# A change to a kernel

A Trainium2 kernel in Tile for eight cores. Each change is traced through the code before it is run; then its result is given, and at the end why.

## The inputs

From the reference program:

~~~python
kernel_name = 'mk_adj_preln_d1_adj_r2_1bc152'
_drawn_inputs = setup_float32
def setup_float32(seed: int=0):
    np.random.seed(seed)
    _w = jnp.asarray
    def _rec_inputs():
        import jax
        import jax.numpy as jnp
        _gk = jax.random.key(0)
        x = -0.0002928 + 1 * jax.random.normal(jax.random.fold_in(_gk, 1), (4096, 256), jnp.float32)
        _w = (1.0 + jnp.arange(4096, dtype=jnp.float32)) ** (-0.5)
        _w = _w / _w.mean()
        _pij = jnp.clip(0.00195312 * _w[:, None] * _w[None, :], 0.0, 1.0)
        _a = jax.random.uniform(jax.random.fold_in(_gk, 2), (4096, 4096)) < _pij
        _a = jnp.logical_or(_a, jnp.swapaxes(_a, -1, -2))
        _a = jnp.logical_or(_a, jnp.eye(4096, dtype=bool))
        _af = _a.astype(jnp.float32)
        _af = _af * jax.random.uniform(jax.random.fold_in(_gk, 3), (4096, 4096), jnp.float32, 0.05, 5.41998)
        adj = _af
        return (x, adj)
    x, adj = _rec_inputs()
    def _L0_gnn_setup():
        import jax, jax.numpy as jnp
        import numpy as np
        N = 4096
        D = 256
        key = jax.random.key(0)
        ks = jax.random.split(key, 6)
        s = 1.0 / np.sqrt(D)
        return {'x': jax.random.normal(ks[0], (N, D), jnp.float32), 'spatial_encoding': jax.random.normal(ks[1], (N, N), jnp.float32), 'edge_encoding': jax.random.normal(ks[2], (N, N), jnp.float32), 'Wq': jax.random.normal(ks[3], (D, D), jnp.float32) * s, 'bq': jnp.zeros((D,), jnp.float32), 'Wk': jax.random.normal(ks[4], (D, D), jnp.float32) * s, 'bk': jnp.zeros((D,), jnp.float32), 'Wv': jax.random.normal(ks[5], (D, D), jnp.float32) * s, 'bv': jnp.zeros((D,), jnp.float32)}
    _L0_gnn_all = _L0_gnn_setup()
    _L0_gnn_in = {k: v for k, v in _L0_gnn_all.items() if k in ('Wq', 'bq', 'Wk', 'bk', 'Wv', 'bv')}
    del _L0_gnn_all
    return {'x': x, 'adj': adj, 'L0_gnn_Wq': _L0_gnn_in['Wq'], 'L0_gnn_bq': _L0_gnn_in['bq'], 'L0_gnn_Wk': _L0_gnn_in['Wk'], 'L0_gnn_bk': _L0_gnn_in['bk'], 'L0_gnn_Wv': _L0_gnn_in['Wv'], 'L0_gnn_bv': _L0_gnn_in['bv']}
def setup_float32(seed=0):
    import zlib
    import numpy as np
    out = dict(_drawn_inputs(seed))
    spreads = {'L0_gnn_bq': (0.0, 0.71), 'L0_gnn_bk': (0.0, 0.8), 'L0_gnn_bv': (0.0, 0.1)}
    factors = {}
    for name, (base, spread) in spreads.items():
        noise = np.random.default_rng([zlib.crc32(name.encode()), seed]).standard_normal(out[name].shape)
        drawn = base * np.exp(spread * noise) if base else spread * noise
        out[name] = jnp.asarray(drawn.astype(out[name].dtype))
    for name, factor in factors.items():
        out[name] = (out[name] * factor).astype(out[name].dtype)
    return out
def setup_inputs():
    return {k: jnp.asarray(v).astype(jnp.bfloat16) for k, v in setup_float32(0).items()}
~~~

## The kernel

This version passes the check below.

~~~python
import concourse.bass as bass
from concourse import mybir
from concourse.masks import make_identity
F32 = mybir.dt.float32
BF16 = mybir.dt.bfloat16
U32 = mybir.dt.uint32
ALU = mybir.AluOpType
ACTF = mybir.ActivationFunctionType
AX = mybir.AxisListType
ENG = mybir.EngineType
GROUPS = [list(range(8))]
def input_shard_spec():
    return {}
def kernel(tc, ins, outs):
    nc = tc.nc
    x, adj = ins["x"], ins["adj"]
    Wq, bq, Wk = ins["L0_gnn_Wq"], ins["L0_gnn_bq"], ins["L0_gnn_Wk"]
    Wv, bv = ins["L0_gnn_Wv"], ins["L0_gnn_bv"]
    out = outs[0]
    pid_sp = nc.sync.partition_id()
    def after(one, other):
        tc.add_manual_dep(
            one.ins, other.ins.name,
            mybir.DependencyInfo(mybir.DependencyClass.Sync, mybir.DependencyReason.DATA), reason="dma order",
        )
    def behind(one, other):
        tc.add_manual_dep(
            one.ins, other.ins.name,
            mybir.DependencyInfo(mybir.DependencyClass.NoSync, mybir.DependencyReason.SCHED_ONLY), reason="queue order",
        )
    with (
        tc.tile_pool(name="const", bufs=1) as cp,
        tc.tile_pool(name="work", bufs=3) as wp,
        tc.tile_pool(name="psS", bufs=3, space=bass.MemoryType.PSUM) as psS,
        tc.tile_pool(name="psO", bufs=1, space=bass.MemoryType.PSUM) as psO,
        tc.tile_pool(name="psM", bufs=1, space=bass.MemoryType.PSUM) as psM,
        tc.manual_schedule(engines={ENG.PE, ENG.Activation, ENG.DVE, ENG.SP}),
    ):
        def big(name):
            return psS.tile([128, 1024], F32, name=name, tag="s")
        def small(name, shape=(128, 4), dt=F32):
            return psM.tile(list(shape), dt, name=name, tag="m")
        wq_sb = cp.tile([128, 2, 256], BF16, name="wq_sb")
        wk_sb = cp.tile([128, 2, 256], BF16, name="wk_sb")
        nc.scalar.dma_start(out=wq_sb[:], in_=Wq[:, :].rearrange("(h p) d -> p h d", p=128))
        nc.scalar.dma_start(out=wk_sb[:], in_=Wk[:, :].rearrange("(h p) d -> p h d", p=128))
        pid_act = nc.scalar.partition_id()
        xq = cp.tile([128, 2, 2, 256], BF16, name="xq")
        xv = x[:, :].rearrange("(a r b i p) d -> b a i r (p d)", a=4, r=8, b=2, i=32, p=2)
        for b in range(2):
            eng, pid = (nc.sync, pid_sp) if b == 0 else (nc.scalar, pid_act)
            eng.dma_start(
                out=xq[:, b].rearrange("q p d -> q (p d)"),
                in_=xv[b][:, :, bass.ds(pid, 1), :].rearrange("a i r e -> a i (r e)"),
            )
        adj_sb = [cp.tile([128, 4, 1024], BF16, name=f"adj{m}") for m in range(4)]
        av = adj[:, :].rearrange("(m r t j) (a k) -> m t a j r k", m=4, r=8, t=4, j=32, a=4)
        def load_adj(m, t, eng=nc.sync, pid=pid_sp):
            return eng.dma_start(
                out=adj_sb[m][:, t, :],
                in_=av[m, t][:, :, bass.ds(pid, 1), :].rearrange("a j r k -> a j (r k)"),
            )
        wv_sb = cp.tile([128, 2, 256], BF16, name="wv_sb")
        brow = cp.tile([1, 256], BF16, name="brow")
        bvb = cp.tile([128, 256], BF16, name="bvb")
        bvb3 = cp.tile([128, 128], BF16, name="bvb3")
        for t in range(3):
            load_adj(0, t)
        nc.gpsimd.dma_start(out=wv_sb[:], in_=Wv[:, :].rearrange("(h p) d -> p h d", p=128))
        nc.gpsimd.dma_start(out=brow[:], in_=bq[:].rearrange("(o d) -> o d", o=1))
        load_adj(0, 3, nc.gpsimd, nc.gpsimd.partition_id())
        eps = cp.tile([128, 1], F32, name="eps")
        nc.vector.memset(eps[:], 1e-5)
        ones = cp.tile([1, 8], BF16, name="ones")
        nc.vector.memset(ones[:], 1.0)
        junk = cp.tile([128, 2], F32, name="junk")
        nc.scalar.activation(out=junk[:, 0:1], in_=eps[:], func=ACTF.Abs_reciprocal_sqrt)
        zeros = cp.tile([128, 512], BF16, name="zeros")
        nc.vector.memset(zeros[:], 0.0)
        warm = psO.tile([128, 512], F32, name="warm", tag="O")
        def keep_busy(n, cols=512):
            for _ in range(n):
                nc.tensor.matmul(warm[:, 0:cols], lhsT=zeros[:, 0:128], rhs=zeros[:, 0:cols], start=True, stop=True)
        keep_busy(9)
        mr = cp.tile([128, 32], BF16, name="mr")
        nc.gpsimd.memset(mr[:], 0.0)
        ident = cp.tile([128, 128], BF16, name="ident")
        make_identity(nc, ident[:])
        m2i = cp.tile([128, 4], BF16, name="m2i")
        nc.gpsimd.tensor_scalar(out=m2i[:], in0=ident[:, 0:4], scalar1=-2.0, scalar2=None, op0=ALU.mult)
        V_own = cp.tile([128, 4, 2, 129], BF16, name="V_own")
        nc.gpsimd.memset(V_own[:, :, :, 128:129], 1.0)
        def unit(m, h):
            return 2 * (m - 2) + h
        xr = cp.tile([128, 2, 256], BF16, name="xr")
        xr3 = cp.tile([128, 4, 128], BF16, name="xr3")
        hT_own = cp.tile([128, 2, 2, 128, 2], BF16, name="hT_own")
        sts, mvs, rss, hns = [], [], [], []
        for b in range(2):
            sts.append(wp.tile([128, 2, 6], F32, name="st", tag="st", bufs=2))
            mvs.append(wp.tile([128, 2, 2], F32, name="mv", tag="mv", bufs=2))
            rss.append(wp.tile([128, 2], F32, name="rs", tag="rs", bufs=2))
            hns.append(wp.tile([128, 2, 256], BF16, name="hn", tag="hn", bufs=2))
        def ln_stats(b, p):
            nc.vector.bn_stats(out=sts[b][:, p, :], in_=xq[:, b, p, :])
        def ln_std(b):
            for p in range(2):
                nc.vector.bn_aggr(out=mvs[b][:, p, :], in_=sts[b][:, p, :])
            nc.scalar.activation(
                out=rss[b][:], in_=mvs[b][:, :, 1], func=ACTF.Abs_reciprocal_sqrt, bias=eps[:], scale=1.0
            )
        def ln_scale(b):
            for p in range(2):
                nc.vector.tensor_scalar(
                    out=hns[b][:, p, :], in0=xq[:, b, p, :], scalar1=mvs[b][:, p, 0:1], scalar2=rss[b][:, p : p + 1],
                    op0=ALU.subtract, op1=ALU.mult,
                )
        def ln_flip(b, p):
            hps = psS.tile([128, 2, 128], BF16, name="hps", tag="s")
            for dh in range(2):
                nc.tensor.transpose(hps[:, dh, :], hns[b][:, p, 128 * dh : 128 * dh + 128], ident[:])
            return nc.scalar.activation(out=hT_own[:, b, :, :, p], in_=hps[:], func=ACTF.Relu)
        bqc = cp.tile([128, 2], BF16, name="bqc")
        bp = cp.tile([128, 2], F32, name="bp")
        ln_stats(0, 0)
        ln_stats(0, 1)
        ln_std(0)
        ln_scale(0)
        ln_stats(1, 0)
        ln_stats(1, 1)
        ln_flip(0, 0)
        ln_flip(0, 1)
        ln_std(1)
        ln_scale(1)
        A = cp.tile([128, 2, 256], BF16, name="A")
        aps = big("aps")
        for mh in range(2):
            for kh in range(2):
                nc.tensor.matmul(
                    aps[:, 256 * mh : 256 * mh + 256], lhsT=wq_sb[:, kh, 128 * mh : 128 * mh + 128],
                    rhs=wk_sb[:, kh, :], start=(kh == 0), stop=(kh == 1),
                )
        bps = small("bps")
        for h in range(2):
            nc.tensor.matmul(
                bps[:, h : h + 1], lhsT=brow[:, 128 * h : 128 * h + 128], rhs=ones[:, 0:1], start=True, stop=True
            )
        nc.scalar.copy(out=A[:].rearrange("d h e -> d (h e)"), in_=aps[:, 0:512])
        keep_busy(3)
        ln_flip(1, 0)
        last_relu = ln_flip(1, 1)
        wvT = cp.tile([128, 2, 256], BF16, name="wvT")
        wps = psS.tile([128, 2, 256], BF16, name="wps", tag="s")
        for vh in range(2):
            for dh in range(2):
                nc.tensor.transpose(
                    wps[:, dh, 128 * vh : 128 * vh + 128], wv_sb[:, vh, 128 * dh : 128 * dh + 128], ident[:]
                )
        nc.scalar.copy(out=wvT[:], in_=wps[:])
        nc.scalar.activation(out=junk[:, 1:2], in_=rss[1][:, 0:1], func=ACTF.Exp)
        nc.vector.tensor_copy(out=bqc[:], in_=bps[:, 0:2])
        bps2 = small("bps2")
        for eh in range(2):
            for kh in range(2):
                nc.tensor.matmul(
                    bps2[:, eh : eh + 1], lhsT=wk_sb[:, kh, 128 * eh : 128 * eh + 128], rhs=bqc[:, kh : kh + 1],
                    start=(kh == 0), stop=(kh == 1),
                )
        nc.vector.tensor_copy(out=bp[:], in_=bps2[:, 0:2])
        qp = cp.tile([128, 2, 2, 128, 2], BF16, name="qp")
        def q_proj(b):
            qps = big("qps")
            for eh in range(2):
                for dh in range(2):
                    nc.tensor.matmul(
                        qps[:, 256 * eh : 256 * eh + 256], lhsT=A[:, dh, 128 * eh : 128 * eh + 128],
                        rhs=hT_own[:, b, dh].rearrange("d c p -> d (c p)"), start=(dh == 0), stop=(dh == 1),
                    )
            for eh in range(2):
                nc.vector.tensor_scalar(
                    out=qp[:, eh, b].rearrange("e c p -> e (c p)"), in0=qps[:, 256 * eh : 256 * eh + 256],
                    scalar1=bp[:, eh : eh + 1], scalar2=1.0 / 32.0, op0=ALU.add, op1=ALU.mult,
                )
        q_proj(0)
        q_proj(1)
        vps = big("vps")
        for b in range(2):
            for p in range(2):
                for dh in range(2):
                    nc.tensor.matmul(
                        vps[:, 512 * b + 256 * p : 512 * b + 256 * p + 256], lhsT=hT_own[:, b, dh, :, p],
                        rhs=wvT[:, dh, :], start=(dh == 0), stop=(dh == 1),
                    )
        nc.scalar.copy(out=V_own[:, :, :, 0:128], in_=vps[:].rearrange("q (m c v) -> q m c v", m=4, c=2))
        hT = cp.tile([128, 8, 2, 2, 4, 64], BF16, name="hT")
        V = cp.tile([128, 8, 4, 2, 129], BF16, name="V")
        xb = cp.tile([128, 2, 256], F32, name="xb")
        xb3 = cp.tile([128, 4, 128], F32, name="xb3")
        Stile, mxs, Sbs, Ps, PTs, Os = {}, {}, {}, {}, {}, {}
        mps, nps, nm = {}, {}, {}
        def open_group(m):
            if m not in mxs:
                mxs[m] = wp.tile([128, 3, 4], BF16, name="mx", tag="mx", bufs=4)
        def open_sb(m, t):
            if (m, t) not in Sbs:
                Sbs[m, t] = wp.tile([128, 1024], F32, name="sb", tag="sb", bufs=9)
        def qk_bank(m, t, S, rhs, dhs=range(2)):
            c0 = 32 * m + 16 * (t % 2)
            for dh in dhs:
                for a in range(4):
                    nc.tensor.matmul(
                        S[32 * a : 32 * a + 32, :],
                        lhsT=qp[:, dh, t // 2, c0 : c0 + 16, :].rearrange("e c p -> e (c p)"), rhs=rhs(dh, a),
                        start=(dh == 0), stop=(dh == 1), tile_position=(0, 32 * a),
                    )
        pairs = [[(2, 0)], [(3, 0)], [(0, 1), (1, 1)], [(2, 1)], [(3, 1)]]
        banks = {}
        def half_bank(t, b):
            if (t, b) not in banks:
                pair = [p for p in pairs if (t, b) in p]
                if pair:
                    S = big("S2")
                    for i, key in enumerate(pair[0]):
                        banks[key] = S[:, 512 * i : 512 * i + 512]
                elif t == 0:
                    banks[t, b] = psO.tile([128, 512], F32, name="S0", tag="O")[:]
                else:
                    banks[t, b] = small("S1", (128, 512))[:]
            return banks[t, b]
        def qk_half(m, t, b, dhs=range(2)):
            qk_bank(m, t, half_bank(t, b), lambda dh, a: hT[:, :, b, dh, a, :], dhs)
        def add_half(m, t, b):
            open_group(m)
            open_sb(m, t)
            return nc.vector.tensor_tensor_reduce(
                out=Sbs[m, t][:].rearrange("q (r b c) -> q r b c", r=8, b=2)[:, :, b, :],
                in0=banks[t, b].rearrange("q (r c) -> q r c", r=8),
                in1=adj_sb[m][:, t, :].rearrange("q (r b c) -> q r b c", r=8, b=2)[:, :, b, :],
                scale=1.0, scalar=-3.0e38, op0=ALU.add, op1=ALU.max, accum_out=mxs[m][:, 1 + b, t : t + 1],
            )
        def join_halves(m, t0, t1):
            return nc.vector.tensor_tensor(
                out=mxs[m][:, 0, t0:t1], in0=mxs[m][:, 1, t0:t1], in1=mxs[m][:, 2, t0:t1], op=ALU.max
            )
        def qk(m, t):
            Stile[m, t] = big("S")
            for h in range(2):
                qk_bank(
                    m, t, Stile[m, t][:, 512 * h : 512 * h + 512], lambda dh, a: hT[:, 4 * h : 4 * h + 4, :, dh, a, :]
                )
        def add(m, t):
            open_group(m)
            open_sb(m, t)
            nc.vector.tensor_tensor_reduce(
                out=Sbs[m, t][:], in0=Stile[m, t][:], in1=adj_sb[m][:, t, :],
                scale=1.0, scalar=-3.0e38, op0=ALU.add, op1=ALU.max, accum_out=mxs[m][:, 0, t : t + 1],
            )
        Scs, Shs = {}, {}
        queue = []
        def on_pool(op):
            if queue:
                behind(op, queue[-1])
            queue.append(op)
        def copy_out(m, t):
            open_group(m)
            open_sb(m, t)
            Scs[m, t] = wp.tile([128, 1024], F32, name="sc", tag="sc", bufs=3)
            nc.scalar.copy(out=Scs[m, t][:], in_=Stile[m, t][:])
        def sum16(m, t):
            Shs[m, t] = wp.tile([128, 1024], BF16, name="sh", tag="sh", bufs=3)
            on_pool(nc.gpsimd.tensor_tensor(out=Shs[m, t][:], in0=Scs[m, t][:], in1=adj_sb[m][:, t, :], op=ALU.add))
        def sum32(m, t):
            on_pool(nc.gpsimd.tensor_tensor(out=Sbs[m, t][:], in0=Scs[m, t][:], in1=adj_sb[m][:, t, :], op=ALU.add))
        def max16(m, t):
            nc.vector.tensor_scalar(
                out=Shs[m, t][:], in0=Shs[m, t][:], scalar1=0.0, scalar2=-3.0e38, op0=ALU.add, op1=ALU.max,
                accum_out=mxs[m][:, 0, t : t + 1],
            )
        def bias_whole():
            on_pool(nc.gpsimd.tensor_tensor(out=xb[:], in0=xr[:], in1=bvb[:].unsqueeze(1).to_broadcast([128, 2, 256]), op=ALU.add))
        def bias_halves():
            on_pool(nc.gpsimd.tensor_tensor(
                out=xb3[:], in0=xr3[:], in1=bvb3[:].unsqueeze(1).to_broadcast([128, 4, 128]), op=ALU.add
            ))
        def mx_flip(m, t0, t1):
            mps[m, t0] = small("mps", (4, 128))
            nc.tensor.matmul(
                mps[m, t0][0 : t1 - t0], lhsT=mxs[m][:, 0, t0:t1], rhs=ident[:], start=True, stop=True,
                tile_position=(0, 0),
            )
        def mx_fold(m, t0, t1):
            n = t1 - t0
            nc.vector.tensor_reduce(
                out=mr[0:n], in_=mps[m, t0][0:n].rearrange("t (a j) -> t j a", a=4), axis=AX.X, op=ALU.max
            )
        def mx_back(m, t0, t1):
            n = t1 - t0
            nps[m, t0] = small("nps")
            for a in range(4):
                nc.tensor.matmul(
                    nps[m, t0][32 * a : 32 * a + 32, 0:n], lhsT=mr[:], rhs=m2i[:, 0:n],
                    start=True, stop=True, tile_position=(0, 32 * a),
                )
        def mx_out(m, t0, t1):
            nm[m] = nm.get(m) or wp.tile([128, 4], F32, name="nm", tag="nm", bufs=4)
            nc.scalar.copy(out=nm[m][:, t0:t1], in_=nps[m, t0][:, 0 : t1 - t0])
        def expo(m, t):
            Ps[m, t] = wp.tile([128, 1024], BF16, name="P", tag="P", bufs=6)
            nc.scalar.activation(
                out=Ps[m, t][:], in_=Sbs[m, t][:], func=ACTF.Exp, bias=nm[m][:, t : t + 1], scale=2.0
            )
        def flip(m, t):
            if m not in PTs:
                PTs[m] = wp.tile([128, 16, 4, 32], U32, name="PT", tag="PT", bufs=3)
            nc.vector.transpose(
                out=PTs[m][:, :, t, :], in_=Ps[m, t][:].bitcast(U32).rearrange("q (b i) -> q b i", i=32)
            )
        def values(m, ks):
            PTb = PTs[m][:].bitcast(BF16).rearrange("k b t (j p) -> k b t j p", p=2)
            if m not in Os:
                Os[m] = psO.tile([128, 2, 129], F32, name="O", tag="O")
            for k in ks:
                b, r, p = k // 16, (k // 2) % 8, k % 2
                for t in range(4):
                    nc.tensor.matmul(
                        Os[m][32 * t : 32 * t + 32].rearrange("q c v -> q (c v)"), lhsT=PTb[:, 2 * r + b, t, :, p],
                        rhs=V[:, r, 2 * b + p].rearrange("k c v -> k (c v)"),
                        start=(k == 0), stop=(k == 31), tile_position=(0, 32 * t),
                    )
        def values_half(m, h, ks):
            PTb = PTs[m][:].bitcast(BF16).rearrange("k b t (j p) -> k b (t j) p", p=2)
            if (m, h) not in Os:
                pool, tag = (psO, "O") if m == 0 or (m, h) == (2, 0) else (psS, "s")
                Os[m, h] = pool.tile([128, 129], F32, name="Oh", tag=tag)
            for k in ks:
                b, r, p = k // 16, (k // 2) % 8, k % 2
                for c in range(2):
                    nc.tensor.matmul(
                        Os[m, h][64 * c : 64 * c + 64, :], lhsT=PTb[:, 2 * r + b, 64 * h : 64 * h + 64, p],
                        rhs=V[:, r, 2 * b + p, c, :], start=(k == 0), stop=(k == 31), tile_position=(0, 64 * c),
                    )
        every = cp.tile([128, 2, 8, 256], BF16, name="every")
        ob = cp.tile([128, 2, 256], BF16, name="ob")
        ri = cp.tile([128, 6], F32, name="ri")
        every3 = cp.tile([64, 4, 8, 256], BF16, name="every3")
        ob3 = cp.tile([128, 4, 128], BF16, name="ob3")
        def recip(m):
            nc.vector.reciprocal(out=ri[:, 4 + m : 5 + m], in_=Os[m][:, 0, 128:129])
        ots = {}
        def norm(m):
            ot = ots[m] = wp.tile([128, 256], F32, name="ot", tag="ot", bufs=2)
            nc.scalar.activation(
                out=ot[:].rearrange("q (c v) -> q c v", c=2), in_=Os[m][:, :, 0:128], func=ACTF.Copy, scale=ri[:, 4 + m : 5 + m]
            )
        def resid(m):
            on_pool(nc.gpsimd.tensor_tensor(out=ob[:, m], in0=ots[m][:], in1=xb[:, m], op=ALU.add))
        def norm_half(m, h):
            u = unit(m, h)
            nc.vector.reciprocal(out=ri[:, u : u + 1], in_=Os[m, h][:, 128:129])
            return nc.vector.scalar_tensor_tensor(
                out=ob3[:, u, :], in0=Os[m, h][:, 0:128], scalar=ri[:, u : u + 1], in1=xb3[:, u, :],
                op0=ALU.mult, op1=ALU.add,
            )
        with tc.collective(replica_groups=GROUPS, shared_outs=[hT[:], V[:]], sems=5) as cc:
            s = cc.sems
            n, trig = [], []
            for k, (b, d0, d1) in enumerate([(0, 0, 2), (1, 0, 1), (1, 1, 2)]):
                n.append(cc.remote_dma_broadcast_einops(
                    hT[:, :, b, d0:d1].rearrange("d r h a c -> d r (h a c)"),
                    hT_own[:, b, d0:d1].rearrange("d h c p -> d (h c p)"),
                    remote_sem=s[k], repeat="R p f -> S p R f",
                ))
                trig.append(cc.last_trigger)
                cc.wait_inc(s[k], n[k], acquire=[hT[:, :, b, d0:d1]])
            for t in range(4):
                load_adj(1, t) if t else after(load_adj(1, t), last_relu)
            qk_half(0, 1, 0)
            qk_half(0, 2, 0)
            add_half(0, 1, 0)
            qk_half(0, 3, 0)
            v_gate = add_half(0, 2, 0)
            for b in range(2):
                n.append(cc.remote_dma_broadcast_einops(
                    V[:, :, 2 * b : 2 * b + 2].rearrange("d r m c v -> d r (m c v)"),
                    V_own[:, 2 * b : 2 * b + 2].rearrange("d m c v -> d (m c v)"),
                    remote_sem=s[3 + b], repeat="R p f -> S p R f",
                ))
                trig.append(cc.last_trigger)
                after(trig[-1], v_gate)
            qk_half(0, 3, 1, [0])
            qk_half(0, 0, 0)
            add_half(0, 3, 0)
            qk_half(0, 0, 1, [0])
            add_half(0, 0, 0)
            qk_half(0, 1, 1, [0])
            qk_half(0, 3, 1, [1])
            qk_half(0, 1, 1, [1])
            add_half(0, 3, 1)
            qk_half(0, 0, 1, [1])
            qk_half(0, 2, 1, [0])
            qk_half(0, 2, 1, [1])
            add_half(0, 0, 1)
            qk(1, 1)
            add_half(0, 1, 1)
            add_half(0, 2, 1)
            qk(2, 0)
            adj_gate = join_halves(0, 0, 4)
            after(load_adj(2, 0), adj_gate)
            for t in range(1, 4):
                load_adj(2, t)
            nc.sync.dma_start(
                out=xr[:],
                in_=x[0:2048, :].rearrange("(m r q) d -> q m r d", m=2, r=8)[:, :, bass.ds(pid_sp, 1), :].rearrange(
                    "q m r d -> q m (r d)"
                ),
            )
            nc.sync.dma_start(out=bvb[:], in_=bv[:].rearrange("(o d) -> o d", o=1).to_broadcast([128, 256]))
            for t in range(4):
                load_adj(3, t)
            for m in (2, 3):
                for c in range(2):
                    nc.sync.dma_start(
                        out=xr3[64 * c : 64 * c + 64, unit(m, 0) : unit(m, 0) + 2],
                        in_=x[1024 * m : 1024 * m + 1024, :].rearrange(
                            "(r h q) (c d) -> c q r h d", r=8, h=2, c=2
                        )[c][:, bass.ds(pid_sp, 1)].rearrange("q r h d -> q (r h) d"),
                    )
            nc.sync.dma_start(
                out=bvb3[:], in_=bv[:].rearrange("(c o d) -> c o d", c=2, o=1).to_broadcast([2, 64, 128])
            )
            for b in range(2):
                cc.wait_inc(s[3 + b], n[3 + b], acquire=[V[:, :, 2 * b : 2 * b + 2]])
        with tc.collective(replica_groups=GROUPS, shared_outs=[every[:], every3[:]], sems=6) as cc:
            def send(m):
                n = cc.remote_dma_broadcast_einops(
                    every[:, m], ob[:, m], remote_sem=cc.sems[4 + m], repeat="R p f -> S p R f"
                )
                on_pool(cc.last_trigger)
                cc.wait_inc(cc.sems[4 + m], n, acquire=[every[:, m]])
            def send_half(m, h):
                n, u = 0, unit(m, h)
                for c in range(2):
                    n += cc.remote_dma_broadcast_einops(
                        every3[:, u, :, 128 * c : 128 * c + 128], ob3[64 * c : 64 * c + 64, u, :],
                        remote_sem=cc.sems[u], repeat="R p f -> S p R f",
                    )
                on_pool(cc.last_trigger)
                cc.wait_inc(cc.sems[u], n, acquire=[every3[:, u]])
            add(1, 1)
            mx_flip(0, 0, 4)
            qk(1, 2)
            copy_out(2, 0)
            mx_fold(0, 0, 4)
            mx_back(0, 0, 4)
            qk(1, 0)
            add(1, 2)
            mx_out(0, 0, 4)
            expo(0, 0)
            qk(1, 3)
            add(1, 0)
            expo(0, 2)
            qk(3, 0)
            add(1, 3)
            expo(0, 3)
            qk(2, 2)
            copy_out(3, 0)
            flip(0, 2)
            flip(0, 0)
            mx_flip(1, 0, 4)
            qk(2, 1)
            expo(0, 1)
            mx_fold(1, 0, 4)
            flip(0, 3)
            qk(2, 3)
            flip(0, 1)
            sum16(2, 0)
            mx_back(1, 0, 4)
            values(0, range(0, 4))
            add(2, 1)
            mx_out(1, 0, 4)
            expo(1, 3)
            values(0, range(4, 12))
            add(2, 2)
            sum32(2, 0)
            expo(1, 0)
            values(0, range(12, 20))
            max16(2, 0)
            expo(1, 2)
            values(0, range(20, 24))
            add(2, 3)
            values(0, range(24, 28))
            bias_whole()
            expo(1, 1)
            values(0, range(28, 32))
            flip(1, 0)
            qk(3, 1)
            sum16(3, 0)
            flip(1, 2)
            qk(3, 3)
            recip(0)
            flip(1, 3)
            copy_out(3, 1)
            flip(1, 1)
            mx_flip(2, 0, 4)
            norm(0)
            qk(3, 2)
            mx_fold(2, 0, 4)
            sum16(3, 1)
            add(3, 3)
            values(1, range(0, 4))
            add(3, 2)
            mx_back(2, 0, 4)
            values(1, range(4, 8))
            mx_out(2, 0, 4)
            expo(2, 2)
            values(1, range(8, 12))
            resid(0)
            send(0)
            values(1, range(12, 16))
            max16(3, 0)
            expo(2, 3)
            sum32(3, 0)
            values(1, range(16, 20))
            max16(3, 1)
            values(1, range(20, 24))
            flip(2, 2)
            expo(2, 0)
            mx_flip(3, 0, 4)
            values(1, range(24, 28))
            mx_fold(3, 0, 4)
            flip(2, 3)
            values(1, range(28, 32))
            expo(2, 1)
            sum32(3, 1)
            flip(2, 0)
            mx_back(3, 0, 4)
            values_half(2, 1, range(0, 8))
            recip(1)
            values_half(2, 1, range(8, 16))
            mx_out(3, 0, 4)
            norm(1)
            flip(2, 1)
            expo(3, 0)
            values_half(2, 1, range(16, 32))
            resid(1)
            send(1)
            expo(3, 1)
            values_half(2, 0, range(0, 8))
            flip(3, 0)
            bias_halves()
            values_half(2, 0, range(8, 16))
            expo(3, 3)
            values_half(2, 0, range(16, 24))
            flip(3, 1)
            values_half(2, 0, range(24, 32))
            norm_half(2, 1)
            send_half(2, 1)
            expo(3, 2)
            values_half(3, 0, range(0, 8))
            norm_half(2, 0)
            send_half(2, 0)
            values_half(3, 0, range(8, 16))
            flip(3, 3)
            values_half(3, 0, range(16, 24))
            flip(3, 2)
            values_half(3, 0, range(24, 32))
            values_half(3, 1, range(0, 8))
            norm_half(3, 0)
            send_half(3, 0)
            values_half(3, 1, range(8, 32))
            last_norm = norm_half(3, 1)
            send_half(3, 1)
            for m, h in ((0, None), (1, None), (2, 0), (3, 0), (2, 1), (3, 1)):
                if h is None:
                    nc.sync.dma_start(
                        out=out[1024 * m : 1024 * m + 1024, :].rearrange("(r q) d -> q r d", r=8), in_=every[:, m]
                    )
                    continue
                store = nc.sync.dma_start(
                    out=out[1024 * m : 1024 * m + 1024, :].rearrange("(r h q) d -> h q r d", r=8, h=2)[h],
                    in_=every3[:, unit(m, h)],
                )
                if (m, h) in ((3, 0), (2, 1),):
                    after(store, last_norm)
~~~

## The check

Each version is built for the chip and then run in the instruction-level simulator with its race detector on. The run must end, and the outputs must be finite and agree with the reference within bounds. A version can fail by a data race, a semaphore race, a deadlock, NaN or inf, wrong values, a read of memory that it has not written, or a refusal by the build. The simulator fills memory that was never written with NaN and refuses most reads of bytes that still belong to an earlier tile. Tile gives a tile its slot at its first write; tiles of one tag take their slots in the order in which the code first writes them, while other ready work may be reordered; a deadlock over slots is found when the kernel is built.

## Change 1, to the kernel above

~~~diff
--- before.py
+++ after.py
@@ -93,7 +93,9 @@
         def unit(m, h):
             return 2 * (m - 2) + h
         xr = cp.tile([128, 2, 256], BF16, name="xr")
-        xr3 = cp.tile([128, 4, 128], BF16, name="xr3")
+        xr3 = cp.tile([128, 3, 128], BF16, name="xr3")
+        bvb4 = cp.tile([64, 128], BF16, name="bvb4")
+        xr4 = cp.tile([64, 2, 128], BF16, name="xr4")
         hT_own = cp.tile([128, 2, 2, 128, 2], BF16, name="hT_own")
         sts, mvs, rss, hns = [], [], [], []
         for b in range(2):
@@ -195,7 +197,8 @@
         hT = cp.tile([128, 8, 2, 2, 4, 64], BF16, name="hT")
         V = cp.tile([128, 8, 4, 2, 129], BF16, name="V")
         xb = cp.tile([128, 2, 256], F32, name="xb")
-        xb3 = cp.tile([128, 4, 128], F32, name="xb3")
+        xb3 = cp.tile([128, 3, 128], F32, name="xb3")
+        xb4 = cp.tile([64, 2, 128], F32, name="xb4")
         Stile, mxs, Sbs, Ps, PTs, Os = {}, {}, {}, {}, {}, {}
         mps, nps, nm = {}, {}, {}
         def open_group(m):
@@ -280,7 +283,10 @@
             on_pool(nc.gpsimd.tensor_tensor(out=xb[:], in0=xr[:], in1=bvb[:].unsqueeze(1).to_broadcast([128, 2, 256]), op=ALU.add))
         def bias_halves():
             on_pool(nc.gpsimd.tensor_tensor(
-                out=xb3[:], in0=xr3[:], in1=bvb3[:].unsqueeze(1).to_broadcast([128, 4, 128]), op=ALU.add
+                out=xb3[:], in0=xr3[:], in1=bvb3[:].unsqueeze(1).to_broadcast([128, 3, 128]), op=ALU.add
+            ))
+            on_pool(nc.gpsimd.tensor_tensor(
+                out=xb4[:], in0=xr4[:], in1=bvb4[:].unsqueeze(1).to_broadcast([64, 2, 128]), op=ALU.add
             ))
         def mx_flip(m, t0, t1):
             mps[m, t0] = small("mps", (4, 128))
@@ -339,11 +345,35 @@
                         Os[m, h][64 * c : 64 * c + 64, :], lhsT=PTb[:, 2 * r + b, 64 * h : 64 * h + 64, p],
                         rhs=V[:, r, 2 * b + p, c, :], start=(k == 0), stop=(k == 31), tile_position=(0, 64 * c),
                     )
+        def values_quarter(t, ks):
+            PTb = PTs[3][:].bitcast(BF16).rearrange("k b t (j p) -> k b t j p", p=2)
+            if (t, "q") not in Os:
+                Os[t, "q"] = psS.tile([128, 129], F32, name="Oq", tag="s")
+            for k in ks:
+                b, r, p = k // 16, (k // 2) % 8, k % 2
+                for c in range(2):
+                    q = 32 * (2 * (k % 2) + c)
+                    nc.tensor.matmul(
+                        Os[t, "q"][q : q + 32, :], lhsT=PTb[:, 2 * r + b, t, :, p], rhs=V[:, r, 2 * b + p, c, :],
+                        start=(k < 2), stop=(k >= 30), tile_position=(0, q),
+                    )
+        def norm_quarter(t):
+            part = wp.tile([64, 129], F32, name="part", tag="part", bufs=2)
+            O, i = Os[t, "q"], t - 2
+            nc.vector.tensor_tensor(out=part[:], in0=O[0:64, :], in1=O[64:128, :], op=ALU.add)
+            nc.vector.reciprocal(out=ri4[:, i : i + 1], in_=part[:, 128:129])
+            return nc.vector.scalar_tensor_tensor(
+                out=ob4[:, i, :], in0=part[:, 0:128], scalar=ri4[:, i : i + 1], in1=xb4[:, i, :],
+                op0=ALU.mult, op1=ALU.add,
+            )
         every = cp.tile([128, 2, 8, 256], BF16, name="every")
         ob = cp.tile([128, 2, 256], BF16, name="ob")
         ri = cp.tile([128, 6], F32, name="ri")
-        every3 = cp.tile([64, 4, 8, 256], BF16, name="every3")
-        ob3 = cp.tile([128, 4, 128], BF16, name="ob3")
+        every3 = cp.tile([64, 3, 8, 256], BF16, name="every3")
+        every4 = cp.tile([32, 2, 8, 256], BF16, name="every4")
+        ob3 = cp.tile([128, 3, 128], BF16, name="ob3")
+        ob4 = cp.tile([64, 2, 128], BF16, name="ob4")
+        ri4 = cp.tile([64, 2], F32, name="ri4")
         def recip(m):
             nc.vector.reciprocal(out=ri[:, 4 + m : 5 + m], in_=Os[m][:, 0, 128:129])
         ots = {}
@@ -420,23 +450,33 @@
             for m in (2, 3):
                 for c in range(2):
                     nc.sync.dma_start(
-                        out=xr3[64 * c : 64 * c + 64, unit(m, 0) : unit(m, 0) + 2],
+                        out=xr3[64 * c : 64 * c + 64, unit(m, 0) : min(unit(m, 0) + 2, 3)],
                         in_=x[1024 * m : 1024 * m + 1024, :].rearrange(
                             "(r h q) (c d) -> c q r h d", r=8, h=2, c=2
-                        )[c][:, bass.ds(pid_sp, 1)].rearrange("q r h d -> q (r h) d"),
-                    )
+                        )[c][:, bass.ds(pid_sp, 1), 0 : 4 - m].rearrange("q r h d -> q (r h) d"),
+                    )
+            for c in range(2):
+                nc.sync.dma_start(
+                    out=xr4[32 * c : 32 * c + 32],
+                    in_=x[3072:4096, :].rearrange("(r t q) (c d) -> c q r t d", r=8, t=4, c=2)[c][
+                        :, bass.ds(pid_sp, 1), 2:4
+                    ].rearrange("q r t d -> q (r t) d"),
+                )
+            nc.sync.dma_start(
+                out=bvb4[:], in_=bv[:].rearrange("(c o d) -> c o d", c=2, o=1).to_broadcast([2, 32, 128])
+            )
             nc.sync.dma_start(
                 out=bvb3[:], in_=bv[:].rearrange("(c o d) -> c o d", c=2, o=1).to_broadcast([2, 64, 128])
             )
             for b in range(2):
                 cc.wait_inc(s[3 + b], n[3 + b], acquire=[V[:, :, 2 * b : 2 * b + 2]])
-        with tc.collective(replica_groups=GROUPS, shared_outs=[every[:], every3[:]], sems=6) as cc:
+        with tc.collective(replica_groups=GROUPS, shared_outs=[every[:], every3[:], every4[:]], sems=7) as cc:
             def send(m):
                 n = cc.remote_dma_broadcast_einops(
-                    every[:, m], ob[:, m], remote_sem=cc.sems[4 + m], repeat="R p f -> S p R f"
+                    every[:, m], ob[:, m], remote_sem=cc.sems[5 + m], repeat="R p f -> S p R f"
                 )
                 on_pool(cc.last_trigger)
-                cc.wait_inc(cc.sems[4 + m], n, acquire=[every[:, m]])
+                cc.wait_inc(cc.sems[5 + m], n, acquire=[every[:, m]])
             def send_half(m, h):
                 n, u = 0, unit(m, h)
                 for c in range(2):
@@ -446,6 +486,15 @@
                     )
                 on_pool(cc.last_trigger)
                 cc.wait_inc(cc.sems[u], n, acquire=[every3[:, u]])
+            def send_quarter(t):
+                n, i = 0, t - 2
+                for c in range(2):
+                    n += cc.remote_dma_broadcast_einops(
+                        every4[:, i, :, 128 * c : 128 * c + 128], ob4[32 * c : 32 * c + 32, i, :],
+                        remote_sem=cc.sems[3 + i], repeat="R p f -> S p R f",
+                    )
+                on_pool(cc.last_trigger)
+                cc.wait_inc(cc.sems[3 + i], n, acquire=[every4[:, i]])
             add(1, 1)
             mx_flip(0, 0, 4)
             qk(1, 2)
@@ -564,13 +613,16 @@
             values_half(3, 0, range(16, 24))
             flip(3, 2)
             values_half(3, 0, range(24, 32))
-            values_half(3, 1, range(0, 8))
+            values_quarter(3, range(0, 8))
             norm_half(3, 0)
             send_half(3, 0)
-            values_half(3, 1, range(8, 32))
-            last_norm = norm_half(3, 1)
-            send_half(3, 1)
-            for m, h in ((0, None), (1, None), (2, 0), (3, 0), (2, 1), (3, 1)):
+            values_quarter(3, range(8, 32))
+            norm_quarter(3)
+            send_quarter(3)
+            values_quarter(2, range(0, 32))
+            last_norm = norm_quarter(2)
+            send_quarter(2)
+            for m, h in ((0, None), (1, None), (2, 0), (3, 0), (2, 1)):
                 if h is None:
                     nc.sync.dma_start(
                         out=out[1024 * m : 1024 * m + 1024, :].rearrange("(r q) d -> q r d", r=8), in_=every[:, m]
@@ -580,5 +632,9 @@
                     out=out[1024 * m : 1024 * m + 1024, :].rearrange("(r h q) d -> h q r d", r=8, h=2)[h],
                     in_=every3[:, unit(m, h)],
                 )
-                if (m, h) in ((3, 0), (2, 1),):
+                if (m, h) in ((3, 0), (2, 1)):
                     after(store, last_norm)
+            for t in (3, 2):
+                nc.sync.dma_start(
+                    out=out[3072:4096, :].rearrange("(r t q) d -> t q r d", r=8, t=4)[t], in_=every4[:, t - 2]
+                )
~~~

### Trace

1. The diff, hunk by hunk.
- `xr3` loses its fourth unit; `bvb4` [64,128] and `xr4` [64,2,128] are new in `cp`.
- `xb3` loses a unit; `xb4` [64,2,128] F32 is new.
- `bias_halves` gets a second Pool add into `xb4`.
- `values_quarter(t, ks)` writes one [128,129] PSUM tile in `psS`, tag "s". `norm_quarter(t)` has a `part` tile (`wp`, bufs=2), `ri4`, `ob4`.
- `every3` goes from 4 units to 3; `every4` [32,2,8,256], `ob4`, `ri4` are new.
- Loads: `xr3` slices change; `xr4` and `bvb4` loads are added on SP.
- The collective goes to 7 semaphores; `send` moves to 5 + m; `send_quarter` uses 3 + i.
- The tail replaces `values_half(3, 1, ...)` by quarters 3 then 2, and two stores replace the (3,1) store.

2. Loads. For m=2, `unit(m, 0) : min(unit(m, 0) + 2, 3)` is 0:2 and `0 : 4 - m` is 0:2. For m=3 it is 2:3 and 0:1. The shapes agree, and all three units are written on both 64-row halves. `xr4`: c=0 fills partitions 0:32, c=1 fills 32:64, with source [32, 2, 128] for t=2,3 at the core's r. `bvb4` takes [2,32,128], which is 64 partitions. All are written before `bias_halves` reads them under the same names. This closes.

3. `values_quarter`. For k=0: p=0, c=0 gives q=0, c=1 gives q=32. For k=1: q=64 and q=96. For k=2 the writes return to q=0 and 32 with `start=(k < 2)` false. k=30 and 31 end the four chains. `lhsT` is 128 by 32 and `rhs` 128 by 129, 516 bytes of one bank. Could one chain's start clear another's bits? On the PSUM page of the Trainium skill the zero region is the bank times the quadrants written, and each chain owns one quadrant. The accumulation is sound: even k lands in rows 0:64 and odd k in rows 64:128, so their sum is the wanted result for both column halves.

4. Slots of `psS`, 3 of tag "s". The last first-writes are Oh(2,1), Oh(3,0), Oq(3), Oq(2). Oq(2) may take the slot of Oh(2,1), whose reader `norm_half(2, 1)` is written well before. No cycle. Both `flip(3, 3)` and `flip(3, 2)` precede the quarters, so every `PTs[3]` block read has a writer.

5. `norm_quarter`, first line: `nc.vector.tensor_tensor(out=part[:], in0=O[0:64, :], in1=O[64:128, :], op=ALU.add)`. `O` is `Os[t, "q"]`, a `psS` tile, so both tensor inputs lie in PSUM. Is that legal on VectorE? The Trainium skill, on its PSUM page, says that a VectorE instruction may have one tensor input in PSUM and that a second is read as zeros with no error on the chip. Neither exception (pointer scalars, the match pairs) applies. The old code never does this: `add` and `add_half` pair a PSUM bank with `adj_sb` in SBUF, and `norm_half` pairs PSUM with `xb3`. So the operand breaks a hardware rule. A builder that checks the rule refuses it. If it went through with the chip's behaviour, `part` would hold the even-k sums only, and numerator and denominator would both omit the odd keys: finite but different values for the last 64 rows of each core's block.

6. The rest of `norm_quarter`: `reciprocal` reads `part[:, 128:129]`, then `scalar_tensor_tensor` reads `part` and `xb4`, both in SBUF from partition 0. Legal. `part` has two buffers for two tiles.

7. Semaphores. Units u = 0 (2,0), 1 (2,1), 2 (3,0) use `sems[u]`; quarters use 3 and 4; `send` uses 5 and 6. That is seven distinct, matching `sems=7`. In `send_quarter`, n sums two broadcasts and each `wait_inc` acquires `every4[:, i]`, so the new stores read acquired bytes. Triggers join the Pool chain in the order they are written. `every4[:, i, :, 128*c : ...]` for c=0,1 covers all 256 columns. The out view `(r t q)` with t=3 and 2 covers the rows the dropped (3,1) store covered. This closes.

8. Space, since the kernel is large. Old `cp` in bytes per partition: wq 1024, wk 1024, xq 2048, adj 32768, wv 1024, brow 512, bvb 512, bvb3 256, eps+ones+junk 28, zeros 1024, mr 64, ident 256, m2i 8, V_own 2064, xr 1024, xr3 1024, hT_own 2048, bqc+bp 12, A 1024, wvT 1024, qp 2048, hT 16384, V 16512, xb 2048, xb3 2048, every 8192, ob 1024, ri 24, every3 16384, ob3 1024. Sum 114456.
Old `wp`: st 96, mv 32, rs 16, hn 2048, mx 96, sb 9·4096 = 36864, sc 12288, sh 6144, nm 64, P 12288, PT 24576, ot 2048. Sum 96560.
Old total 211016. The SBUF page of the Trainium skill gives about 208 KiB usable, about 212,800 bytes, so about 1,800 bytes were free before padding.

9. The growth: xr3 -256, bvb4 +256, xr4 +512, xb3 -512, xb4 +1024, every3 -4096, every4 +8192, ob3 -256, ob4 +512, ri4 +8, part 2·516 = +1032. Net +6416. A tile with fewer partitions still costs its bytes on all 128, so the 32-partition `every4` is charged in full. New total 217432, which is about 4,600 bytes over about 212,800. Rounding each tile to 32 bytes adds 376 to the old sum (211392, still under) and makes the new one 217888, over by about 5,100. Could lifetimes rescue it? `cp` has bufs=1 with one name per tile and stays open to the end, and no `wp` tag was reduced. Nothing printed frees those bytes.

10. Weighing. Space is decided at the build and exceeds the limit by about 4.5 KiB on every schedule; its uncertainty is that the usable size is given as approximate. The two PSUM inputs of `nc.vector.tensor_tensor` in `norm_quarter` are a second, independent breach: a refusal as well if the builder checks it, otherwise wrong values if the run reproduces the chip. Slots, semaphores, loads and accumulation all close. The forecast is a refusal by the build, with wrong values next and a pass only if the limit is looser and the double PSUM read is accepted and honoured.

Verdict before the run: the build refuses it (chance of passing: 8 in 100).

### Result

The version was refused by the build.

~~~text
AssertionError: tensor_tensor: in0 and in1 cannot both be in PSUM; an instruction reads at most one non-scalar input from PSUM (copy one to SBUF first)
~~~

## Why change 1 failed

Another version passed the same check. Against the failing version:

~~~diff
--- before.py
+++ after.py
@@ -206,7 +206,7 @@
                 mxs[m] = wp.tile([128, 3, 4], BF16, name="mx", tag="mx", bufs=4)
         def open_sb(m, t):
             if (m, t) not in Sbs:
-                Sbs[m, t] = wp.tile([128, 1024], F32, name="sb", tag="sb", bufs=9)
+                Sbs[m, t] = wp.tile([128, 1024], F32, name="sb", tag="sb", bufs=8)
         def qk_bank(m, t, S, rhs, dhs=range(2)):
             c0 = 32 * m + 16 * (t % 2)
             for dh in dhs:
@@ -270,7 +270,7 @@
             Scs[m, t] = wp.tile([128, 1024], F32, name="sc", tag="sc", bufs=3)
             nc.scalar.copy(out=Scs[m, t][:], in_=Stile[m, t][:])
         def sum16(m, t):
-            Shs[m, t] = wp.tile([128, 1024], BF16, name="sh", tag="sh", bufs=3)
+            Shs[m, t] = wp.tile([128, 1024], BF16, name="sh", tag="sh", bufs=2)
             on_pool(nc.gpsimd.tensor_tensor(out=Shs[m, t][:], in0=Scs[m, t][:], in1=adj_sb[m][:, t, :], op=ALU.add))
         def sum32(m, t):
             on_pool(nc.gpsimd.tensor_tensor(out=Sbs[m, t][:], in0=Scs[m, t][:], in1=adj_sb[m][:, t, :], op=ALU.add))
@@ -360,7 +360,9 @@
         def norm_quarter(t):
             part = wp.tile([64, 129], F32, name="part", tag="part", bufs=2)
             O, i = Os[t, "q"], t - 2
-            nc.vector.tensor_tensor(out=part[:], in0=O[0:64, :], in1=O[64:128, :], op=ALU.add)
+            odd = wp.tile([64, 129], F32, name="odd", tag="odd", bufs=2)
+            nc.scalar.copy(out=odd[:], in_=O[64:128, :])
+            nc.vector.tensor_tensor(out=part[:], in0=O[0:64, :], in1=odd[:], op=ALU.add)
             nc.vector.reciprocal(out=ri4[:, i : i + 1], in_=part[:, 128:129])
             return nc.vector.scalar_tensor_tensor(
                 out=ob4[:, i, :], in0=part[:, 0:128], scalar=ri4[:, i : i + 1], in1=xb4[:, i, :],
~~~

The message names a `tensor_tensor` whose `in0` and `in1` are both in PSUM. The new first line of work in `norm_quarter` is such an instruction: `nc.vector.tensor_tensor(out=part[:], in0=O[0:64, :], in1=O[64:128, :], op=ALU.add)`. There `O` is `Os[t, "q"]`, made by `psS.tile([128, 129], F32, name="Oq", tag="s")`, and `psS` is a PSUM pool. The quarter scheme splits even and odd `k` over rows 0:64 and 64:128 of one PSUM tile, so the two halves have to be added, and the change adds them straight from PSUM. Other VectorE sums of the passing kernel pair a PSUM tile with SBUF: `add` and `add_half` with `adj_sb`, `norm_half` with `xb3`.

The rule is in the message, and the PSUM page of the Trainium skill states the same: at most one tensor input of a VectorE instruction from PSUM.

In the repair, `nc.scalar.copy(out=odd[:], in_=O[64:128, :])` moves the odd half into the SBUF tile `odd`, and the add takes `in1=odd[:]`. That cures the fault: one tensor input remains in PSUM. The repair also lowers `sb` to `bufs=8` and `sh` to `bufs=2`, which gives back SBUF; the message does not speak of space.

On a chip. The build refuses this version, so no program exists and nothing reaches a chip.

The trace in hindsight. The forecast was right. Step 5 decided it: it quoted the add, placed both inputs in `psS` and applied the one-PSUM-input rule, which is the message's rule. Step 10 leaned on the space sum as the main ground and put this breach second; the build reported the operand. The sums recount: 114456, 96560, growth 6416, total 217432, which is about 4,600 over about 212,800. Whether the version would also have been refused for space is not run. The repair frees 4096 + 2048 bytes and adds 1032 for `odd`, giving 212320, so that second suspicion is likely sound but no message confirms it. The result settles step 5's doubt whether the builder checks the rule.

To carry over. When a change adds two parts of one PSUM accumulator on VectorE, check where each tensor input lives: at most one may be in PSUM, so the other has to be copied to SBUF first.
